# A change to a kernel

A Trainium2 kernel in raw Bass. Each change is traced through the code before it is run; then its result is given, and at the end why.

## The inputs

The reference program's inputs, by name, type and shape:

~~~text
L0_attn_x: float32 [2, 1024, 128]
L0_attn_W_qkv_v: float32 [32, 128]
L0_attn_W_qkv_u: float32 [384, 32]
L0_attn_W_o_v: float32 [32, 128]
L0_attn_W_o_u: float32 [128, 32]
L0_ffn_gate_w: float32 [128, 32]
L0_ffn_shared_gate_w: float32 [128, 256]
L0_ffn_shared_up_w: float32 [128, 256]
L0_ffn_shared_down_w: float32 [256, 128]
L0_ffn_routed_gate_w: float32 [32, 128, 256]
L0_ffn_routed_up_w: float32 [32, 128, 256]
L0_ffn_routed_down_w: float32 [32, 256, 128]
~~~

## The kernel

This version passes the check below. Parts that the changes do not touch are left out, as marked.

~~~python
from contextlib import ExitStack
import concourse.bass as bass
from concourse import mybir
F32 = mybir.dt.float32
BF16 = mybir.dt.bfloat16
I32 = mybir.dt.int32
U32 = mybir.dt.uint32
ALU = mybir.AluOpType
ACT = mybir.ActivationFunctionType
AX_X = mybir.AxisListType.X
P = 128
BANK = 512
TILES = 16
QUADS = TILES // 4
TOKENS = TILES * P
EXPERTS = 32
INNER = 256
WROW = 3 * INNER
PAGE = P // 2
TURNS = EXPERTS
SLOTS = 2 * TURNS * PAGE
assert (TOKENS - 1) // PAGE <= TURNS
ROW = P + 4
NOWHERE = 4 * TOKENS
EPS = 1e-5
RSQRT_SEED = 0x5F3759DF
TWO_BF16_ONES = 0x3F803F80
NEWTON_STEPS = 3
HEADS = 16
HD = 8
SEQ = 1024
GH = 4
GROUPS = 2 * HEADS // GH
UNITS = 2 * GROUPS
CHUNKS = SEQ // P
QW = 512
STEPS = CHUNKS * GH
AHEAD = 8
MBLOCKS = GH * QW // P
STACKS = GROUPS // 2
Q_OF_K = (3, 2, 1)
QK_ROWS = sum(Q_OF_K) * HD
M_ROWS = 3
HALF = P // 2
SCALE = float(HD) ** -0.5
HEAD_OF_STEP = (2, 3, 0, 1)
def max_block(s):
    low_high, pair_of_tile, tile = s % 2, s // 2 % 2, s // 4
    return 2 * low_high + pair_of_tile, tile
def blocks_beside(u, c):
    at = [MBLOCKS * (u + 1) + AHEAD + 2 * c + i for i in range(2)]
    return [j for j in at if j < MBLOCKS * UNITS]
SCORE_BANKS = (4, 5, 7)
O_CHUNK, M_CHUNK = 2, 5
def bank_users():
    users = [("m", 0)]
    for u in range(UNITS):
        for c in range(CHUNKS):
            users += [("score", STEPS * u + GH * c + k) for k in range(GH)]
            if c == O_CHUNK and u:
                users.append(("o", u - 1))
            if c == M_CHUNK and u + 1 < UNITS:
                users.append(("m", u + 1))
    return users + [("o", UNITS - 1)]
USERS = bank_users()
TURN_OF = {user: i for i, user in enumerate(USERS)}
class Tally:
    def __init__(self, sem):
        self.sem, self.base, self.n = sem, 0, 0
    def done(self, ins):
        ins.then_inc(self.sem, 1)
        self.n += 1
        return self.base + self.n
def ring_signals(n, j, r):
    tiles_per_ffn = len(range(r % 4, TURNS, 4))
    return 16 * n * tiles_per_ffn + 4 * (j - r % 4)
def at_least(eng, sem, value):
    if not isinstance(value, int) or value > 0:
        eng.wait_ge(sem, value)
def build(nc, x_in, w_qkv_v, w_qkv_ut, w_o_v, w_o_ut, gate_w, sh_gate, sh_up, sh_down, r_gate, r_up, r_down, out):
    x_view = x_in.rearrange("b (t p) h -> p (b t) h", p=P)
    out_view = out.rearrange("b (t p) h -> p (b t) h", p=P)
    with ExitStack() as ctx:
        def sb(name, shape, dt=F32):
            return ctx.enter_context(nc.sbuf_tensor(name, shape, dt))
        def sem(name):
            return ctx.enter_context(nc.semaphore(name))
        rows_dram = [nc.dram_tensor(f"rows{n}", (SLOTS, ROW), F32, kind="Internal").ap() for n in range(2)]
        y_dram = [nc.dram_tensor(f"y{n}", (TOKENS, P), F32, kind="Internal").ap() for n in range(2)]
        q_dram = nc.dram_tensor("q_parts", (3, P, 2 * SEQ), BF16, kind="Internal").ap()
        k_dram = nc.dram_tensor("k_parts", (3, 2 * P, SEQ), BF16, kind="Internal").ap()
        pair = [ctx.enter_context(nc.psum_tensor(f"pair{i}", [P, 2 * BANK], F32)) for i in range(2)]
        bank = [pair[i // 2][:, i % 2 * BANK:(i % 2 + 1) * BANK] for i in range(4)]
        bank += [ctx.enter_context(nc.psum_tensor(f"bank{i}", [P, BANK], F32))[:, :] for i in range(4, 8)]
# ... lines 95 to 109 left out
        before = sb("before", [P, P], BF16)
# ... lines 111 to 149 left out
        prob = [arena[:, i * BANK:(i + 1) * BANK] for i in range(8)]
# ... lines 151 to 157 left out
        v_grp = [arena2[:, i] for i in range(2)]
# ... lines 159 to 166 left out
        oT = sb("oT", [P, QW])
# ... lines 168 to 232 left out
        prob_ready = sem("prob_ready")
        pv_done = sem("pv_done")
        oT_ready = sem("oT_ready")
# ... lines 236 to 253 left out
        def _(sp):
            for g in range(QUADS):
                sp.dma_start(xres[:, quad(g), :], x_view[:, quad(g), :]).then_inc(x_loaded[g], 16)
            for dst, src in ((gate_sb[:, :], gate_w), (w_sh[:, 0:INNER], sh_gate), (w_sh[:, INNER:2 * INNER], sh_up),
                             (w_sh[:, 2 * INNER:].rearrange("p (c h) -> p c h", c=2), sh_down.rearrange("(c p) h -> p c h", p=P)),
                             (wv_sb[:, :], w_qkv_v), (wut_sb[:, :], w_qkv_ut), (wov_sb[:, :], w_o_v), (wout_sb[:, :], w_o_ut)):
                sp.dma_start(dst, src).then_inc(small_loaded, 16)
            sp.wait_ge(consts_ready, 1)
            sp.dma_start(rows_dram[0].rearrange("(j p) r -> p j r", p=P),
                         empty_row[:, :].unsqueeze(1).broadcast_to([P, TURNS, ROW])).then_inc(prefilled[0], 16)
            w3 = w_exp[:, :].rearrange("p (e w) -> p e w", w=WROW)
            step = EXPERTS // 4
            for e in range(0, EXPERTS, step):
                sp.dma_start(w3[:, e:e + step, 0:INNER], r_gate[e:e + step].rearrange("e h i -> h e i")).then_inc(experts_loaded, 16)
                sp.dma_start(w3[:, e:e + step, INNER:2 * INNER], r_up[e:e + step].rearrange("e h i -> h e i")).then_inc(experts_loaded, 16)
                for c in range(2):
                    sp.dma_start(w3[:, e:e + step, 2 * INNER + c * P:2 * INNER + (c + 1) * P],
                                 r_down[e:e + step, c * P:(c + 1) * P, :].rearrange("e p h -> p e h")).then_inc(experts_loaded, 16)
            def ffn(n):
                sp.wait_ge(scattered, 16 * TILES * (n + 1))
                def load(j, r):
                    at_least(sp, xeT_ps, n * TURNS + j - 3)
                    at_least(sp, ids_done, n * TURNS + j - 3)
                    sp.dma_start(xe[r][:, :], rows_dram[n].rearrange("(s q) r -> s q r", s=2)[:, bass.ds(j * PAGE, PAGE), :]).then_inc(xe_loaded[r], 16)
                    if n == 0:
                        sp.dma_start(rows_dram[1][bass.ds(j * P, P), :], empty_row[:, :]).then_inc(prefilled[1], 16)
                for r in range(4):
                    load(r, r)
                with sp.Fori(1, TURNS // 4) as k:
                    for r in range(4):
                        load(4 * k + r, r)
                for i in range(4):
                    sp.wait_ge(y_stored[i], ring_signals(n + 1, i, i))
                y_view = y_dram[n].rearrange("(t p) h -> p t h", p=P)
                for g in range(QUADS):
                    sp.dma_start(y_back[:, quad(g), :], y_view[:, quad(g), :]).then_inc(y_loaded[g], 16)
            def attention():
                def store_parts(i):
                    b, half = i // 4, i % 2
                    sp.wait_ge(part2_sb, i + 1)
                    if i // 2 % 2:
                        sp.dma_start(k_dram[:, b * P:(b + 1) * P, half * QW:(half + 1) * QW].rearrange("c p t -> p c t"),
                                     part_sb[i % 4]).then_inc(parts_stored[i % 4], 16)
                    else:
                        for c in range(3):
                            dst = q_dram[c, b * HALF:(b + 1) * HALF, half * 2 * QW:(half + 1) * 2 * QW]
                            sp.dma_start(dst.rearrange("r (h t) -> r h t", t=QW), part_sb[i % 4][:, c, :])\
                                .then_inc(parts_stored[i % 4], 16)
                def load_stacks(g):
                    r = g % STACKS
                    for a in range(2):
                        row = HALF * a
                        for part, n in enumerate(Q_OF_K):
                            rows = slice(row, row + n * HD)
                            row += n * HD
                            q = q_dram[0:n, (2 * g + a) * HD:(2 * g + a + 1) * HD, :]
                            k = k_dram[part, (2 * g + a) * 2 * HD:(2 * g + a + 1) * 2 * HD, :].rearrange("(d l) t -> d (l t)", l=2)
                            sp.dma_start(q_stack[r][rows, :, :, :].rearrange("p a l t -> p (a l t)"), q).then_inc(stack_loaded[r], 16)
                            sp.dma_start(k_stack[r][rows, :, :].rearrange("p l t -> p (l t)"),
                                         k.unsqueeze(0).broadcast_to([n, HD, 2 * SEQ])).then_inc(stack_loaded[r], 16)
                def load_m(u):
                    r, half = u // 2 % STACKS, u % 2
                    sp.wait_ge(mT_ready, u + 1)
                    for a in range(2):
                        row = HALF * a + QK_ROWS
                        dst = q_stack[r][row:row + M_ROWS, half, :, :].rearrange("o l t -> o (l t)")
                        src = mT[a * 3 * MBLOCKS // 2:(a + 1) * 3 * MBLOCKS // 2, :]
                        sp.dma_start(dst, src).then_inc(m_loaded[half], 16)
                for i in range(4):
                    store_parts(i)
                sp.wait_ge(stacks_cleared, 1)
                for i in range(4):
                    sp.wait_ge(parts_stored[i], 16 * part_stores(i))
                load_stacks(0)
                load_stacks(1)
                for i in range(4, 8):
                    store_parts(i)
                load_stacks(2)
                load_m(0)
                load_stacks(3)
                for i in range(4):
                    sp.wait_ge(parts_stored[i], 32 * part_stores(i))
                for u in range(1, UNITS):
                    load_m(u)
                    done = (u - 1) // 2
                    if u % 2 and 1 <= done <= STACKS:
                        sp.wait_ge(pv_done, CHUNKS * 2 * done)
                        load_stacks(STACKS + done - 1)
            ffn(0)
            attention()
            ffn(1)
            for g in range(QUADS):
                sp.wait_ge(out_ready, g + 1)
                sp.dma_start(out_view[:, quad(g), :], xres[:, quad(g), :]).then_inc(stored, 16)
            sp.wait_ge(stored, 16 * QUADS)
        @block.gpsimd
        def _(pool):
            own = Tally(pool_own)
            nc.gpsimd.memset(empty_row[:, 0:P], 0.0)
            nc.gpsimd.memset(empty_row[:, P:ROW].bitcast(I32), NOWHERE).then_inc(consts_ready, 1)
            nc.gpsimd.memset(identf[:, :], 0.0)
            nc.gpsimd.memset(identb[:, :], 0.0)
            nc.gpsimd.memset(before[:, :], 1.0)
            nc.gpsimd.memset(onesb[:, :], 1.0)
            nc.gpsimd.memset(zeros[:, :], 0.0)
            nc.gpsimd.memset(spare_to[:, 0:1], 0.0)
            nc.gpsimd.iota(xn[:, :, P:ROW].bitcast(I32), pattern=[[P, TILES], [0, 4]], base=0, channel_multiplier=1)
            nc.gpsimd.iota(slot_tile_i[:, :], pattern=[[0, 1]], base=0, channel_multiplier=PAGE)
            w = own.done(nc.gpsimd.iota(iota_i[:, :], pattern=[[-1, EXPERTS]], base=EXPERTS, channel_multiplier=0))
            pool.wait_ge(pool_own, w)
            nc.gpsimd.affine_select(out=identf[:, :], in_=identf[:, :], compare_op=ALU.not_equal, fill=1.0,
                                    base=0, pattern=[[-1, P]], channel_multiplier=1)
# ... lines 366 to 371 left out
            def clear_stacks():
                pool.wait_ge(xn_ready, QUADS)
                pool.wait_ge(pool_own, own.done(nc.gpsimd.memset(v_all[:, :, :], 1.0)))
                for i in range(STACKS):
                    for top in (HALF // 2, HALF + HALF // 2):
                        w = own.done(nc.gpsimd.memset(k_stack[i][top:top + HALF // 2, :, :].bitcast(I32), TWO_BF16_ONES))
                        pool.wait_ge(pool_own, w)
                pool.sem_inc(stacks_cleared, 1)
            def ffn(n):
                pool.wait_ge(prefilled[n], 16 * (1, TURNS)[n])
                for t in range(TILES):
                    if t % 4 == 0:
                        pool.wait_ge(slots_ready, n * QUADS + t // 4 + 1)
                    nc.gpsimd.indirect_dma_start(
                        rows_dram[n], bass.IndirectOffsetOnAxis(slot_i[:, t:t + 1].bitcast(U32), 0),
                        xn[:, t, :], None).then_inc(scattered, 16)
                def store(j, r):
                    pool.wait_ge(y_done, n * TURNS + j + 1)
                    pool.sem_inc(stores_begun, 1)
                    nc.gpsimd.indirect_dma_start(
                        y_dram[n], bass.IndirectOffsetOnAxis(slot_token[:, r:r + 1].bitcast(U32), 0),
                        yb[r % 4][:, :], None, bounds_check=TOKENS - 1, oob_is_err=False).then_inc(y_stored[r % 4], 16)
                with pool.Fori(0, TURNS // 8) as k:
                    for r in range(8):
                        store(8 * k + r, r)
            def attention():
                pool.wait_ge(xn_ready, QUADS + 1)
                nc.gpsimd.memset(mpart[:, :], 0.0)
                for i in range(2):
                    last = nc.gpsimd.memset(arena2[:, i], 0.0)
                pool.wait_ge(pool_own, own.done(last))
                def values(g, r):
                    src = v_all[:, g, :].rearrange("p (c h d) -> p c h d", c=CHUNKS, h=GH)
                    nc.gpsimd.tensor_copy(v_grp[r][:, :, :, 0:HD + 1], src).then_inc(vgrp_ready, 1)
                def m_parts(u):
                    pool.wait_ge(smax_read, MBLOCKS * (u + 1))
                    at_least(pool, mT_ps, u)
                    m = m_of_heads(rowmax[u % 2][:, :])
                    rest = m_of_heads(mrest[:, :])
                    zero = m_of_heads(zeros[:, 0:MBLOCKS])
                    pool.wait_ge(pool_own, own.done(nc.gpsimd.tensor_tensor(mpart_of(0), zero, m, ALU.subtract)))
                    pool.wait_ge(pool_own, own.done(nc.gpsimd.tensor_tensor(rest, m, mpart_of(0), ALU.add)))
                    pool.wait_ge(pool_own, own.done(nc.gpsimd.tensor_tensor(mpart_of(1), zero, rest, ALU.subtract)))
                    pool.wait_ge(pool_own, own.done(nc.gpsimd.tensor_tensor(rest, rest, mpart_of(1), ALU.add)))
                    nc.gpsimd.tensor_tensor(mpart_of(2), zero, rest, ALU.subtract).then_inc(mparts_ready, 1)
                def rest(i):
                    pool.wait_ge(part0_sb, i + 1)
                    nc.gpsimd.tensor_tensor(rest_sb[i % 2], rest_sb[i % 2], part_sb[i % 4][:, 0, :],
                                            ALU.subtract).then_inc(rest_pool_ready, 1)
                def part2(i):
                    pool.wait_ge(part1_sb, i + 1)
                    nc.gpsimd.tensor_tensor(part_sb[i % 4][:, 2, :], rest_sb[i % 2], part_sb[i % 4][:, 1, :],
                                            ALU.subtract).then_inc(part2_sb, 1)
                for i in range(4):
                    part2(i)
                pool.wait_ge(v_sb, 2)
                values(0, 0)
                values(1, 1)
                for i in (4, 6):
                    rest(i)
                    rest(i + 1)
                    part2(i)
                    part2(i + 1)
                m_parts(0)
                pool.wait_ge(v_act_sb, 2)
                for u in range(1, UNITS):
                    m_parts(u)
                    g = u // 2 + 1
                    if u % 2 == 0 and g < GROUPS:
                        pool.wait_ge(pv_done, CHUNKS * (u - 2 + 2))
                        values(g, g % 2)
            clear_stacks()
            ffn(0)
            attention()
            ffn(1)
        @block.scalar
        def _(act):
            def xnT_out(use, g, b):
                act.wait_ge(xnT_ps, use * QUADS + g + 1)
                nc.scalar.activation(xnT[:, g * BANK:(g + 1) * BANK], b, ACT.Copy).then_inc(xnT_ready, 1)
            def transposed(use, first=0, last=QUADS):
                act.wait_ge(rstd_ready, (1, 2 + first // 2, 4)[use])
                for g in range(first, last + 1):
                    if g < last:
                        t = 4 * g + 3
                        nc.scalar.activation(xn_tile(t), xres[:, t, :], ACT.Identity, scale=rstd[:, t:t + 1],
                                             bias=shift[:, t:t + 1]).then_inc(xn_act_ready, 1)
                    if g > first:
                        xnT_out(use, g - 1, bank[(g - 1) % 2])
            def ffn(n):
                transposed(2 * n, first=n * (QUADS - 1))
                act.wait_ge(top_ready, n + 1)
                nc.scalar.activation(escore[:, :], top[:, :], ACT.Exp, scale=-1.0).then_inc(escore_ready, 1)
                for i in range(2 * QUADS):
                    act.wait_ge(shg_ps, 8 * n + i + 1)
                    at_least(act, shh_sb, 8 * n + i - 1)
                    nc.scalar.activation(silu_sb[i % 2], bank[5 * (i % 2)][:, :], ACT.Silu).then_inc(shsilu_sb, 1)
                base = n * TURNS
                def x_out(j, r):
                    act.wait_ge(xeT_ps, base + j + 1)
                    at_least(act, gu_ps, base + j - 1)
                    nc.scalar.activation(xeT[r % 2][:, :], bank[5 + r % 2][:, 0:P], ACT.Copy).then_inc(xeT_sb, 1)
                def silu(j, r):
                    act.wait_ge(gu_ps, base + j + 1)
                    at_least(act, h_done, base + j - 1)
                    nc.scalar.activation(silu_sb[r % 2][:, 0:INNER], bank[r % 2][:, 0:INNER], ACT.Silu).then_inc(silu_done, 1)
                def y_out(j, r):
                    act.wait_ge(y_ps, base + j + 1)
                    at_least(act, y_stored[r % 4], ring_signals(n, j, r))
                    nc.scalar.activation(yb[r % 4][:, :], bank[(4, 7)[r % 2]][:, 0:P], ACT.Copy).then_inc(y_done, 1)
                act.wait_ge(shh_sb, 8 * (n + 1))
                x_out(0, 0)
                def turn(j, r):
                    if not isinstance(j, int) or j + 1 < TURNS:
                        x_out(j + 1, r + 1)
                    silu(j, r)
                    if not isinstance(j, int) or j >= 3:
                        y_out(j - 3, r + 5)
                for j in range(8):
                    turn(j, j)
                with act.Fori(1, TURNS // 8 - 1) as k:
                    for r in range(8):
                        turn(8 * k + r, r)
                for j in range(TURNS - 8, TURNS):
                    turn(j, j)
                for j in range(TURNS - 3, TURNS):
                    y_out(j, j)
            def attention():
                act.wait_ge(weights_ps, 1)
                for part in range(2):
                    nc.scalar.activation(w_qkv[:, part * P:(part + 1) * P].rearrange("p (g d l) -> p g l d", g=HEADS // 2, l=2),
                                         bank[7][:, part * P:(part + 1) * P].rearrange("p (g l d) -> p g l d", l=2, d=HD), ACT.Copy)
                nc.scalar.activation(w_qkv[:, 2 * P:3 * P], bank[7][:, 2 * P:3 * P], ACT.Copy)
                nc.scalar.activation(w_out[:, :], bank[7][:, 3 * P:4 * P], ACT.Copy).then_inc(weights_sb, 1)
                transposed(1, 0, 2)
                def part0(i):
                    act.wait_ge(qk_ps, i + 1)
                    if i >= 4:
                        act.wait_ge(parts_stored[i % 4], 16 * part_stores(i))
                        act.wait_ge(part2_sb, i - 1)
                        nc.scalar.activation(rest_sb[i % 2], bank[4 + i % 4][:, :], ACT.Copy)
                    nc.scalar.activation(part_sb[i % 4][:, 0, :], bank[4 + i % 4][:, :], ACT.Copy).then_inc(part0_sb, 1)
                def part1(i):
                    if i < 4:
                        act.wait_ge(rest_ready, i + 1)
                    else:
                        act.wait_ge(rest_pool_ready, i - 3)
                    nc.scalar.activation(part_sb[i % 4][:, 1, :], rest_sb[i % 2], ACT.Copy).then_inc(part1_sb, 1)
                part0(0)
                for i in range(1, 4):
# ... lines 522 to 525 left out
                for i in (4, 6):
# ... lines 527 to 529 left out
                    part1(i + 1)
                act.wait_ge(stacks_cleared, 1)
                for i in range(2, 4):
                    act.wait_ge(v_ps, i + 1)
                    src = values_src(i)
                    for g in range(HEADS // GH):
                        ins = nc.scalar.activation(values_dst(i, g), src[:, g], ACT.Copy)
                    ins.then_inc(v_act_sb, 1)
                def m_out(u):
                    act.wait_ge(mT_ps, u + 1)
                    at_least(act, m_loaded[(u - 1) % 2], 32 * ((u + 1) // 2))
                    nc.scalar.activation(mT[:, :], ring_bank("m", u)[0:3 * MBLOCKS, 0:P // 2].bitcast(BF16), ACT.Copy).then_inc(mT_ready, 1)
                def yT_out(g):
                    act.wait_ge(yT_ps, g + 1)
                    nc.scalar.activation(xnT[:, g * BANK:(g + 1) * BANK], bank[3], ACT.Copy).then_inc(yT_ready, 1)
                def unit(u):
                    turns_left = UNITS - u
                    for c in range(CHUNKS):
                        for k in range(GH):
                            i = c * GH + k
                            act.wait_ge(score_ps, STEPS * u + i + 1)
                            at_least(act, pv_done, CHUNKS * u + c - 1)
                            nc.scalar.activation(prob[c % 2 * GH + HEAD_OF_STEP[k]], ring_bank("score", STEPS * u + i), ACT.Exp,
                                                 scale=SCALE).then_inc(prob_ready, 1)
                            if i == 2 and u:
                                sums_out(u - 1)
                            if i == GH * M_CHUNK + 4 and turns_left > 1:
                                m_out(u + 1)
                            if turns_left == 2 and i == 28:
                                yT_out(0)
                            if turns_left == 1 and i in (0, 16):
                                yT_out({0: 1, 16: 2}[i])
                            if turns_left == 1 and i in (24, 28):
                                xnT_out(2, {24: 0, 28: 1}[i], bank[3])
                def sums_out(u):
                    act.wait_ge(pv_done, CHUNKS * (u + 1))
                    at_least(act, o_ps, u)
                    nc.scalar.activation(oT[:, :], bank[6], ACT.Copy).then_inc(oT_ready, 1)
                m_out(0)
                nc.scalar.activation(escore[:, :], top[:, :], ACT.Exp)
                for i in range(4):
                    act.wait_ge(parts_stored[i], 32 * part_stores(i))
                for u in range(UNITS):
                    unit(u)
                xnT_out(2, 2, bank[3])
                sums_out(UNITS - 1)
                yT_out(QUADS - 1)
            ffn(0)
            attention()
            ffn(1)
        @block.vector
        def _(dve):
            own = Tally(dve_own)
            def after(ins):
                dve.wait_ge(dve_own, own.done(ins))
            def add_projection(g):
                rows = xres[:, quad(g), :]
                dve.wait_ge(proj_ps, g + 1)
                return nc.vector.tensor_tensor(rows, rows, bank[0].rearrange("p (t h) -> p t h", h=P), ALU.add)\
                    .then_inc(proj_added, 1)
            def statistics(first, last):
                for t in range(4 * first, 4 * last):
                    ins = nc.vector.bn_stats(stats[:, t, :], xres[:, t, :])
                after(ins)
                for t in range(4 * first, 4 * last):
                    ins = nc.vector.bn_aggr(mv[:, t, :], stats[:, t, :])
                after(ins)
            def inverse_std(first, last):
                tiles = slice(4 * first, 4 * last)
                v, r, h = var[:, tiles], rstd[:, tiles], newton[:, tiles]
                after(nc.vector.tensor_scalar(v, mv[:, tiles, 1], EPS, None, ALU.add))
                after(nc.vector.tensor_scalar(seed[:, tiles], v.bitcast(I32), 1, None, ALU.logical_shift_right))
                after(nc.vector.tensor_scalar(r.bitcast(I32), seed[:, tiles], -1.0, float(RSQRT_SEED), ALU.mult, ALU.add))
                for _ in range(NEWTON_STEPS):
                    after(nc.vector.scalar_tensor_tensor(out=h, in0=r, scalar=-0.5, in1=r, op0=ALU.mult, op1=ALU.mult))
                    after(nc.vector.tensor_tensor(h, h, v, ALU.mult))
                    after(nc.vector.scalar_tensor_tensor(out=r, in0=h, scalar=1.5, in1=r, op0=ALU.add, op1=ALU.mult))
            def rows(g, n):
                for t in range(4 * g, 4 * g + n):
                    ins = nc.vector.tensor_scalar(xn_tile(t), xres[:, t, :], mv[:, t, 0:1], rstd[:, t:t + 1],
                                                  ALU.subtract, ALU.mult)
                ins.then_inc(xn_ready, 1)
            def normalize(use, first=0, last=QUADS):
                if use == 2:
                    first = QUADS - 1
                    add_projection(first)
                    dve.wait_ge(proj_added, QUADS)
                    statistics(first, QUADS)
                elif use:
                    for g in range(first, last):
# ... lines 620 to 653 left out
                def sh_product(i):
                    dve.wait_ge(shsilu_sb, 8 * n + i + 1)
                    at_least(dve, shy_ps, 4 * n + i // 2 - 1)
                    nc.vector.tensor_tensor(h_sh[i // 2 % 2][i % 2], bank[1 + 5 * (i % 2)][:, :], silu_sb[i % 2],
                                            ALU.mult).then_inc(shh_sb, 1)
                def sh_add(q):
                    dve.wait_ge(shy_ps, 4 * n + q + 1)
                    nc.vector.scalar_tensor_tensor(out=xres[:, quad(q), :], in0=bank[7].rearrange("p (t h) -> p t h", h=P),
                                                   scalar=0.5, in1=xres[:, quad(q), :], op0=ALU.mult, op1=ALU.add)\
                        .then_inc(shy_added, 1)
# ... lines 664 to 702 left out
                def hT_out(j, r):
                    dve.wait_ge(hT_ps, base + j + 1)
                    at_least(dve, y_ps, base + j - 1)
                    nc.vector.tensor_copy(hT_sb[r % 2], bank[2 + r % 2][:, 0:INNER]).then_inc(hT_done, 1)
                def product(j, r):
                    dve.wait_ge(silu_done, base + j + 1)
                    at_least(dve, hT_ps, base + j - 1)
                    nc.vector.tensor_tensor(h_sb[r % 2], bank[r % 2][:, INNER:2 * INNER], silu_sb[r % 2][:, 0:INNER],
                                            ALU.mult).then_inc(h_done, 1)
                def ids(j, r):
                    dve.wait_ge(xe_loaded[r % 4], ring_signals(n, j, r) + 16)
                    at_least(dve, y_stored[r % 4], ring_signals(n, j, r) - 16)
                    nc.vector.tensor_copy(slot_token[:, r % 8:r % 8 + 1], xe[r % 4][:, P:P + 1].bitcast(I32)).then_inc(ids_done, 1)
                def turn(j, r):
                    product(j, r)
                    if not isinstance(j, int) or j >= 2:
                        hT_out(j - 2, r)
                    if not isinstance(j, int) or j + 1 < TURNS:
                        ids(j + 1, r + 1)
# ... lines 722 to 731 left out
            def attention():
                normalize(1, 0, 2)
                for i in range(4):
                    dve.wait_ge(part0_sb, i + 1)
                    at_least(dve, part2_sb, i - 1)
                    nc.vector.tensor_tensor(rest_sb[i % 2], bank[4 + i % 4][:, :], part_sb[i % 4][:, 0, :],
                                            ALU.subtract).then_inc(rest_ready, 1)
                dve.wait_ge(stacks_cleared, 1)
                for i in range(2):
                    dve.wait_ge(v_ps, i + 1)
                    src = values_src(i)
                    for g in range(HEADS // GH):
                        ins = nc.vector.tensor_copy(values_dst(i, g), src[:, g])
                    ins.then_inc(v_sb, 1)
                normalize(1, 2, 4)
                def row_max(j):
                    u, (h, t) = j // MBLOCKS, max_block(j % MBLOCKS)
                    dve.wait_ge(smax_ps, j + 1)
                    at_least(dve, mparts_ready, u - 1)
                    m = 4 * h + t
                    nc.vector.tensor_reduce(rowmax[u % 2][:, m:m + 1], pair[j % 2][:, :], AX_X, ALU.max).then_inc(smax_read, 1)
                def store_norm(u):
                    dve.wait_ge(o_ps, u + 1)
                    g, t0 = u // 2, 8 * (u // 8) + 4 * (u % 2)
                    o = ring_bank("o", u).rearrange("p (t h d) -> p t h d", t=4, h=GH)
                    after(nc.vector.reciprocal(rden[:, :, :], o[:, :, :, HD]))
                    at = g % STACKS * GH * HD
                    dst = xn[:, t0:t0 + 4, at:at + GH * HD].rearrange("p t (h d) -> p t h d", d=HD)
                    nc.vector.tensor_tensor(dst, o[:, :, :, 0:HD], rden[:, :, :].unsqueeze(3).broadcast_to([P, 4, GH, HD]),
                                            ALU.mult).then_inc(o_normed, 1)
                def unit(u):
                    for c in range(CHUNKS):
                        blocks = blocks_beside(u, c)
                        for j in blocks[0:1]:
                            row_max(j)
                        if c == O_CHUNK and 0 < u < UNITS - 1:
                            store_norm(u - 1)
                        for j in blocks[1:2]:
                            row_max(j)
                def residual(g):
                    add_projection(g)
                    dve.wait_ge(proj_added, g + 1)
                    statistics(g, g + 1)
                for j in range(MBLOCKS + AHEAD):
                    row_max(j)
                for u in range(UNITS):
                    unit(u)
                residual(0)
                residual(1)
                store_norm(UNITS - 2)
                inverse_std(0, 2)
                rows(0, 4)
                rows(1, 4)
                residual(2)
                inverse_std(2, 3)
                rows(2, 4)
                store_norm(UNITS - 1)
            ffn(0)
            attention()
            ffn(1)
            normalize(3)
        @block.tensor
        def _(pe):
            pe.wait_ge(consts_ready, 2)
            def transpose_rows(use, g, b):
                pe.wait_ge(xn_ready, use * QUADS + g + 1)
                if use < 2:
                    pe.wait_ge(xn_act_ready, use * QUADS + g + 1)
                elif g == QUADS - 1:
                    pe.wait_ge(xn_act_ready, 2 * QUADS + 1)
                for t in range(4):
                    ins = nc.tensor.transpose(b[:, t * P:(t + 1) * P], xn_tile(4 * g + t), identf[:, :])
                ins.then_inc(xnT_ps, 1)
            def logits(n, g):
                if n == 0 and g == 0:
                    pe.wait_ge(small_loaded, 16 * 8)
                pe.wait_ge(xnT_ready, 2 * n * QUADS + g + 1)
                for t in range(4 * g, 4 * g + 4):
                    ins = nc.tensor.matmul(bank[2][:, t * EXPERTS:(t + 1) * EXPERTS], xnT[:, t * P:(t + 1) * P], gate_sb[:, :],
                                           start=True, stop=True)
                if g == QUADS - 1:
                    ins.then_inc(logits_ready, 1)
            def ffn(n):
# ... lines 815 to 823 left out
                def sh_up(i):
                    q, c = i // 2, i % 2
                    at_least(pe, shh_sb, 8 * n + i - 1)
                    for part, b in ((0, bank[5 * c]), (INNER, bank[1 + 5 * c])):
                        ins = nc.tensor.matmul(b[:, :], w_sh[:, part + c * P:part + (c + 1) * P], xnT[:, q * BANK:(q + 1) * BANK],
                                               start=True, stop=True)
                    ins.then_inc(shg_ps, 1)
                def sh_down(q):
                    pe.wait_ge(shh_sb, 8 * n + 2 * q + 2)
                    at_least(pe, shy_added, 4 * n + q)
                    for t in range(4):
                        for c in range(2):
                            ins = nc.tensor.matmul(bank[7][:, t * P:(t + 1) * P], h_sh[q % 2][c][:, t * P:(t + 1) * P],
                                                   w_sh[:, 2 * INNER + c * P:2 * INNER + (c + 1) * P], start=(c == 0), stop=(c == 1))
                    ins.then_inc(shy_ps, 1)
# ... lines 839 to 852 left out
                pe.wait_ge(eid_ready, n + 1)
                nc.tensor.matmul(bank[4][0:1, P:2 * P], eid[:, :], identf[:, :], start=True, stop=True).then_inc(eid_row, 1)
                sh_up(4)
                sh_up(5)
# ... lines 857 to 862 left out
                def x_transpose(j, r):
                    pe.wait_ge(xe_loaded[r % 4], ring_signals(n, j, r) + 16)
                    at_least(pe, xeT_sb, base + j - 1)
                    nc.tensor.transpose(bank[5 + r % 2][:, 0:P], xe[r % 4][:, 0:P], identf[:, :]).then_inc(xeT_ps, 1)
                def weights_of(j, count):
                    _, starts = nc.values_load_multi_w_load_instructions(
                        woff[0:1, bass.ds(j, count)], engines=(mybir.EngineType.PE,), min_val=0, max_val=(EXPERTS - 1) * WROW,
                        skip_runtime_bounds_check_because="VectorE takes the minimum of the expert's number and the last one's")
                    return starts
                def gate_up(j, r, e):
                    pe.wait_ge(xeT_sb, base + j + 1)
                    at_least(pe, h_done, base + j - 1)
                    nc.tensor.matmul(bank[r % 2][0:PAGE, :], xeT[r % 2][:, 0:PAGE], w_exp[:, bass.ds(e, 2 * INNER)],
                                     start=True, stop=True)
                    nc.tensor.matmul(bank[r % 2][PAGE:P, :], xeT[r % 2][:, PAGE:P], w_exp[:, j * WROW:j * WROW + 2 * INNER],
                                     start=True, stop=True).then_inc(gu_ps, 1)
                def h_transpose(j, r):
                    pe.wait_ge(h_done, base + j + 1)
                    at_least(pe, hT_done, base + j - 1)
                    for c in range(2):
                        ins = nc.tensor.transpose(bank[2 + r % 2][:, c * P:(c + 1) * P], h_sb[r % 2][:, c * P:(c + 1) * P], identf[:, :])
                    ins.then_inc(hT_ps, 1)
                def down(j, r, e):
                    pe.wait_ge(hT_done, base + j + 1)
                    at_least(pe, y_done, base + j - 1)
                    for c in range(2):
                        at = 2 * INNER + c * P
                        nc.tensor.matmul(bank[(4, 7)[r % 2]][0:PAGE, 0:P], hT_sb[r % 2][:, c * P:c * P + PAGE],
                                         w_exp[:, bass.ds(e + at, P)], start=(c == 0), stop=(c == 1))
                        ins = nc.tensor.matmul(bank[(4, 7)[r % 2]][PAGE:P, 0:P], hT_sb[r % 2][:, c * P + PAGE:(c + 1) * P],
                                               w_exp[:, j * WROW + at:j * WROW + at + P], start=(c == 0), stop=(c == 1))
                    ins.then_inc(y_ps, 1)
# ... lines 895 to 897 left out
                def turn(j, e_down, e_next):
                    if j >= 2:
                        h_transpose(j - 2, j - 2)
                    if j + 2 < TURNS:
                        x_transpose(j + 2, j + 2)
                    if j >= 3:
                        down(j - 3, j - 3, e_down)
                    gate_up(j + 1, j + 1, e_next)
# ... lines 906 to 919 left out
            def attention():
                pe.wait_ge(y_done, TURNS)
                nc.tensor.matmul(bank[7][:, 0:3 * P], wv_sb[:, :], wut_sb[:, :], start=True, stop=True)
                nc.tensor.matmul(bank[7][:, 3 * P:4 * P], wov_sb[:, :], wout_sb[:, :], start=True, stop=True).then_inc(weights_ps, 1)
                def sequence_rows(b):
                    for g in (2 * b, 2 * b + 1):
                        at_least(pe, xnT_ready, QUADS + g - 1)
                        transpose_rows(1, g, bank[g % 2])
                def project_qk(i):
                    b, qk, half = i // 4, i // 2 % 2, i % 2
                    pe.wait_ge(xnT_ready, QUADS + 2 * b + half + 1)
                    at_least(pe, rest_ready, i - 3)
                    nc.tensor.matmul(bank[4 + i % 4][:, :], w_qkv[:, qk * P:(qk + 1) * P],
                                     xnT[:, (2 * b + half) * BANK:(2 * b + half + 1) * BANK], start=True, stop=True).then_inc(qk_ps, 1)
                def project_v(i):
                    for c in range(4):
                        t = 4 * i + c
                        ins = nc.tensor.matmul(v_bank(i)[:, c * P:(c + 1) * P], xnT[:, t * P:(t + 1) * P],
                                               w_qkv[:, 2 * P:3 * P], start=True, stop=True)
                    ins.then_inc(v_ps, 1)
# ... lines 940 to 949 left out
                def bank_free(kind, i):
                    turn = TURN_OF[kind, i] - 3
                    if turn < 0:
                        return
                    kind, i = USERS[turn]
                    if kind == "score":
                        pe.wait_ge(prob_ready, i + 1)
                    elif kind == "o":
                        pe.wait_ge(o_normed, i + 1)
                    else:
                        pe.wait_ge(mT_ready, i + 1)
                def max_scores(j, part):
                    u, (h, t) = j // MBLOCKS, max_block(j % MBLOCKS)
                    g, half, a, l = u // 2, u % 2, h // 2, h % 2
                    rows, r = slice(HALF * a, HALF * a + QK_ROWS), g % STACKS
                    if part == 0:
                        if j % (2 * MBLOCKS) == 0:
                            pe.wait_ge(stack_loaded[r], 16 * 12 * (g // STACKS + 1))
                        at_least(pe, smax_read, j - 1)
                    ins = nc.tensor.matmul(pair[j % 2][:, part * BANK:(part + 1) * BANK], q_stack[r][rows, half, l, t * P:(t + 1) * P],
                                           k_stack[r][rows, l, part * BANK:(part + 1) * BANK], start=True, stop=True)
                    if part == 1:
                        ins.then_inc(smax_ps, 1)
                def scores(u, c, k):
                    h, r, half = HEAD_OF_STEP[k], u // 2 % STACKS, u % 2
                    a, l = h // 2, h % 2
                    rows = slice(HALF * a, HALF * a + QK_ROWS + M_ROWS)
                    i = STEPS * u + GH * c + k
                    bank_free("score", i)
                    nc.tensor.matmul(ring_bank("score", i), k_stack[r][rows, l, c * P:(c + 1) * P],
                                     q_stack[r][rows, half, l, :], start=True, stop=True).then_inc(score_ps, 1)
                def weigh(u, c):
                    pe.wait_ge(prob_ready, STEPS * u + GH * (c + 1))
                    if c == 0:
                        at_least(pe, oT_ready, u)
                    for h in range(GH):
                        ins = nc.tensor.matmul(bank[6][32 * h:32 * (h + 1), :], v_grp[u // 2 % 2][:, c, h, :], prob[c % 2 * GH + h],
                                               start=(c == 0), stop=(c == CHUNKS - 1))
                    ins.then_inc(pv_done, 1)
                def o_transpose(u):
                    pe.wait_ge(oT_ready, u + 1)
                    bank_free("o", u)
                    for t in range(4):
                        ins = nc.tensor.transpose(ring_bank("o", u)[:, t * P:(t + 1) * P], oT[:, t * P:(t + 1) * P], identf[:, :])
                    ins.then_inc(o_ps, 1)
                def m_transpose(u):
                    pe.wait_ge(mparts_ready, u + 1)
                    bank_free("m", u)
                    nc.tensor.transpose(ring_bank("m", u)[:, 0:P // 2].bitcast(BF16), mpart[:, :], identb[:, :]).then_inc(mT_ps, 1)
                def out_transpose(g):
                    if g >= 2:
                        pe.wait_ge(o_normed, UNITS - QUADS + g + 1)
                    pe.wait_ge(smax_read, UNITS * MBLOCKS)
                    at_least(pe, yT_ready, g)
                    if g == QUADS - 1:
                        pe.wait_ge(xnT_ready, 2 * QUADS + g)
                    for t in range(4):
                        ins = nc.tensor.transpose(bank[3][:, t * P:(t + 1) * P], xn_tile(4 * g + t), identf[:, :])
                    ins.then_inc(yT_ps, 1)
                def project_out(g):
                    pe.wait_ge(yT_ready, g + 1)
                    at_least(pe, proj_added, g)
                    for t in range(4):
                        at = (4 * g + t) * P
                        ins = nc.tensor.matmul(bank[0][:, t * P:(t + 1) * P], xnT[:, at:at + P], w_out[:, :], start=True, stop=True)
                    ins.then_inc(proj_ps, 1)
                def next_norm(g):
                    at_least(pe, yT_ready, QUADS - 1)
                    pe.wait_ge(xnT_ready, 2 * QUADS + g)
                    transpose_rows(2, g, bank[3])
                beside = {(2, 6): [(out_transpose, 0)], (2, 7): [(project_out, 0), (out_transpose, 1)],
                          (1, 0): [(project_out, 1)], (1, 3): [(out_transpose, 2)], (1, 4): [(project_out, 2)],
                          (1, 5): [(next_norm, 0)], (1, 6): [(next_norm, 1)], (1, 7): [(next_norm, 2)]}
                def unit(u):
                    if u % 2 == 0:
                        pe.wait_ge(vgrp_ready, u // 2 + 1)
                    pe.wait_ge(m_loaded[u % 2], 32 * (u // 2 + 1))
                    def beside_scores(blocks, c, first):
                        for part in range(2):
                            for j in blocks:
                                max_scores(j, part)
                            scores(u, c, first + part)
                    for c in range(CHUNKS):
                        blocks = blocks_beside(u, c)
                        beside_scores(blocks[0:1], c, 0)
                        beside_scores(blocks[1:2], c, 2)
                        if c:
                            weigh(u, c - 1)
                        elif u:
                            weigh(u - 1, CHUNKS - 1)
                        if c == O_CHUNK and u:
                            o_transpose(u - 1)
                        if c == M_CHUNK and u + 1 < UNITS:
                            m_transpose(u + 1)
                        for work, quad_done in beside.get((UNITS - u, c), ()):
                            work(quad_done)
                for j in range(MBLOCKS):
                    for part in range(2):
                        max_scores(j, part)
                    if j in (8, 9):
                        pe.wait_ge(part0_sb, j - 1)
                        project_v(j - 6)
                pe.wait_ge(v_act_sb, 2)
                for j in range(MBLOCKS, MBLOCKS + AHEAD):
                    for part in range(2):
                        max_scores(j, part)
                    if j == MBLOCKS + 2:
                        m_transpose(0)
                for u in range(UNITS):
                    unit(u)
                weigh(UNITS - 1, CHUNKS - 1)
                logits(1, 0)
                o_transpose(UNITS - 1)
                logits(1, 1)
                out_transpose(QUADS - 1)
                project_out(QUADS - 1)
                logits(1, 2)
            ffn(0)
            attention()
            ffn(1)
_ORDER = ["x", "w_qkv_v", "w_qkv_ut", "w_o_v", "w_o_ut", "gate_w", "sh_gate", "sh_up", "sh_down", "r_gate", "r_up", "r_down"]
def kernel(L0_attn_x, L0_attn_W_qkv_v, L0_attn_W_qkv_u, L0_attn_W_o_v, L0_attn_W_o_u, L0_ffn_gate_w,
           L0_ffn_shared_gate_w, L0_ffn_shared_up_w, L0_ffn_shared_down_w, L0_ffn_routed_gate_w,
           L0_ffn_routed_up_w, L0_ffn_routed_down_w):
    import numpy as np
    import concourse.bacc as bacc
    from concourse.bass_utils import run_bass_kernel_spmd
    arrays = [L0_attn_x, L0_attn_W_qkv_v, np.asarray(L0_attn_W_qkv_u).T, L0_attn_W_o_v, np.asarray(L0_attn_W_o_u).T,
              L0_ffn_gate_w, L0_ffn_shared_gate_w, L0_ffn_shared_up_w, L0_ffn_shared_down_w, L0_ffn_routed_gate_w,
# ... lines 1079 to 1081 left out
    for name, a in zip(_ORDER, arrays):
        a = np.ascontiguousarray(a)
        given[f"in_{name}"] = a
        args.append(nc.dram_tensor(f"in_{name}", a.shape, mybir.dt.from_np(a.dtype), kind="ExternalInput").ap())
    out = nc.dram_tensor("out", given["in_x"].shape, F32, kind="ExternalOutput").ap()
# ... lines 1087 to 1089 left out
~~~

## The check

Each version is built for the chip and then run in the instruction-level simulator with its race detector on. The run must end, and the outputs must be finite and agree with the reference within bounds. A version can fail by a data race, a semaphore race, a deadlock, NaN or inf, wrong values, a read of memory that it has not written, or a refusal by the build. The simulator fills memory that was never written with NaN and refuses most reads of bytes that still belong to an earlier tile.

## Change 1, to the kernel above

~~~diff
--- before.py
+++ after.py
@@ -34,6 +34,8 @@
 UNITS = 2 * GROUPS
 CHUNKS = SEQ // P
 QW = 512
+PARTS = 2
+WEIGHED = QW // PARTS
 STEPS = CHUNKS * GH
 AHEAD = 8
 MBLOCKS = GH * QW // P
@@ -551,9 +553,9 @@
                             at_least(act, pv_done, CHUNKS * u + c - 1)
                             nc.scalar.activation(prob[c % 2 * GH + HEAD_OF_STEP[k]], ring_bank("score", STEPS * u + i), ACT.Exp,
                                                  scale=SCALE).then_inc(prob_ready, 1)
-                            if i == 2 and u:
+                            if i == 3 and u:
                                 sums_out(u - 1)
-                            if i == GH * M_CHUNK + 4 and turns_left > 1:
+                            if i == GH * M_CHUNK + 3 and turns_left > 1:
                                 m_out(u + 1)
                             if turns_left == 2 and i == 28:
                                 yT_out(0)
@@ -762,12 +764,10 @@
                 def unit(u):
                     for c in range(CHUNKS):
                         blocks = blocks_beside(u, c)
-                        for j in blocks[0:1]:
+                        for j in blocks:
                             row_max(j)
                         if c == O_CHUNK and 0 < u < UNITS - 1:
                             store_norm(u - 1)
-                        for j in blocks[1:2]:
-                            row_max(j)
                 def residual(g):
                     add_projection(g)
                     dve.wait_ge(proj_added, g + 1)
@@ -978,14 +978,18 @@
                     bank_free("score", i)
                     nc.tensor.matmul(ring_bank("score", i), k_stack[r][rows, l, c * P:(c + 1) * P],
                                      q_stack[r][rows, half, l, :], start=True, stop=True).then_inc(score_ps, 1)
-                def weigh(u, c):
-                    pe.wait_ge(prob_ready, STEPS * u + GH * (c + 1))
-                    if c == 0:
-                        at_least(pe, oT_ready, u)
+                def weigh(u, c, w):
+                    cols = slice(w * WEIGHED, (w + 1) * WEIGHED)
+                    if w == 0:
+                        pe.wait_ge(prob_ready, STEPS * u + GH * (c + 1))
+                        if c == 0:
+                            at_least(pe, oT_ready, u)
                     for h in range(GH):
-                        ins = nc.tensor.matmul(bank[6][32 * h:32 * (h + 1), :], v_grp[u // 2 % 2][:, c, h, :], prob[c % 2 * GH + h],
-                                               start=(c == 0), stop=(c == CHUNKS - 1))
-                    ins.then_inc(pv_done, 1)
+                        ins = nc.tensor.matmul(bank[6][32 * h:32 * (h + 1), cols], v_grp[u // 2 % 2][:, c, h, :],
+                                               prob[c % 2 * GH + h][:, cols], start=(c == 0 and w == 0),
+                                               stop=(c == CHUNKS - 1 and w == PARTS - 1))
+                    if w == PARTS - 1:
+                        ins.then_inc(pv_done, 1)
                 def o_transpose(u):
                     pe.wait_ge(oT_ready, u + 1)
                     bank_free("o", u)
@@ -1024,19 +1028,19 @@
                     if u % 2 == 0:
                         pe.wait_ge(vgrp_ready, u // 2 + 1)
                     pe.wait_ge(m_loaded[u % 2], 32 * (u // 2 + 1))
-                    def beside_scores(blocks, c, first):
-                        for part in range(2):
-                            for j in blocks:
-                                max_scores(j, part)
-                            scores(u, c, first + part)
                     for c in range(CHUNKS):
                         blocks = blocks_beside(u, c)
-                        beside_scores(blocks[0:1], c, 0)
-                        beside_scores(blocks[1:2], c, 2)
-                        if c:
-                            weigh(u, c - 1)
-                        elif u:
-                            weigh(u - 1, CHUNKS - 1)
+                        weighed = (u, c - 1) if c else (u - 1, CHUNKS - 1)
+                        for w in range(PARTS):
+                            for part in range(2):
+                                for j in blocks[w:w + 1]:
+                                    max_scores(j, part)
+                                scores(u, c, 2 * w + part)
+                            if c != 1 and weighed[0] >= 0:
+                                weigh(*weighed, w)
+                        if c == 1:
+                            for w in range(PARTS):
+                                weigh(*weighed, w)
                         if c == O_CHUNK and u:
                             o_transpose(u - 1)
                         if c == M_CHUNK and u + 1 < UNITS:
@@ -1057,7 +1061,8 @@
                         m_transpose(0)
                 for u in range(UNITS):
                     unit(u)
-                weigh(UNITS - 1, CHUNKS - 1)
+                for w in range(PARTS):
+                    weigh(UNITS - 1, CHUNKS - 1, w)
                 logits(1, 0)
                 o_transpose(UNITS - 1)
                 logits(1, 1)
~~~

### Trace

**Step 1. The hunks.**
- H1: adds `PARTS = 2`, `WEIGHED = 256`.
- H2 (ScalarE `unit`): `sums_out(u - 1)` moves from after `i == 2` to after `i == 3`; `m_out(u + 1)` from `i == 24` to `i == 23`. Touches `oT`, `mT`, `bank[6]`, `pv_done`, `o_ps`, `oT_ready`, `mT_ps`, `mT_ready`, `m_loaded`.
- H3 (VectorE `unit`): both `row_max` calls precede `store_norm`. Touches `smax_ps`, `smax_read`, `o_ps`, `o_normed`.
- H4 (`weigh`): split into two column halves of `bank[6]`; waits only at `w == 0`, `pv_done` only at `w == 1`; new `start`/`stop`.
- H5 (TensorE `unit`): each half of `weigh` follows two `scores`, except at `c == 1`.
- H6: the final `weigh` is called for both halves.

Constants: `GROUPS` = 8, `UNITS` = 16, `CHUNKS` = 8, `STEPS` = 32, `MBLOCKS` = 16. The definition of `ring_bank` is left out; `bank_free` shows the waits at distance 3 in `USERS`.

**Step 2. Accumulation flags (H4).** At `c == 0`, `w == 0`, head `h` writes partitions `32h:32h+32`, columns 0:256, with `start` true. At `w == 1` it writes columns 256:512 without `start`. Do those add onto the previous unit's sums? The Trainium skill, "PSUM — Partial Sum Buffer", states that the start flag clears the written-bits of the whole 2 KiB bank on the quadrants written, and that a matmul without it overwrites where the bit is clear; it lists this as a working idiom provided the columns are disjoint. They are 0:256 and 256:512. Each head owns a quadrant, so `h = 1` does not clear the bits of `h = 0`. Chunks 1 to 7 find bits set in both halves and add. No other printed matmul starts a group in `bank[6]` inside the unit loop (`SCORE_BANKS = (4, 5, 7)`). The `w == 0` half never carries `stop`; the same page says the last flag has no effect on data. `sums_out` reads after `pv_done >= 8(u + 1)`, after the `stop` matmuls. Values are unchanged.

**Step 3. Operands.** `prob[...][:, cols]` is a 256-column unit-step SBUF slice; the output is 256 fp32, inside one bank, at byte 0 or 1024. No new space is taken.

**Step 4. Count and meaning of `pv_done`.** One increment per chunk remains, 128 in all, on the last matmul of `w == 1`. The Trainium skill, "TensorE: Matmul & The Clock Gate", states that matmuls start and end in program order, so it covers `w == 0` too. All eight matmuls of a chunk write `bank[6]` from the full-row tile, by quadrant. Users besides `sums_out`: ScalarE's `at_least(act, pv_done, 8u + c - 1)` guards the overwrite of `prob` slots read by chunk `c - 2`; GpSimd's `values` waits for `8u` at even `u`; SP waits for `16 * done`. Each still follows complete reads. The `w == 1` half has no wait of its own, but it follows the `w == 0` waits on the same queue, and `prob_ready >= 32u + 4(c + 1)` covers all four heads.

**Step 5. New TensorE order, score against prob.** For `c >= 2`, with base `b = 32u + 4c`: scores `b`, `b+1`, weigh(c−1, 0), scores `b+2`, `b+3`, weigh(c−1, 1). At `u = 3, c = 4`, `b = 112`: weigh(3, 3, 0) needs `prob_ready >= 112`, the exps of chunk 3. Those need scores up to 111 and `pv_done >= 26`, weigh(3, 1), issued at the end of chunk 2. Score 114 needs `prob_ready >= 112`, score 115 needs 113. Exp 112 needs `pv_done >= 27`, weigh(3, 2, 1), issued at the end of chunk 3. All producers come earlier in the queue.

**Step 6. Chunk 0 and `sums_out`.** At `u = 1, c = 0`: weigh(0, 7, 0) needs `prob_ready >= 32`. Score 35 needs exp 32, which needs `pv_done >= 7`, weigh(0, 6) from chunk 7 of unit 0. weigh(0, 7, 1) then makes `pv_done` 8. ScalarE runs exps 32 to 35, then `sums_out(0)` waits `pv_done >= 8`: already issued, needing nothing later than exp 32. In chunk 1, scores 36 to 39 need `prob_ready` 34, 35, 36, 37. The last is exp 36, behind `sums_out(0)`, with `pv_done >= 8` and score 36: reachable. Then weigh(1, 0, 0) waits `oT_ready >= 1` before overwriting `bank[6]`. That wait keeps the ScalarE read and both halves' writes apart. At `u = 0, c = 0`, `weighed[0] = -1` skips; at `c = 1` weigh(0, 0) runs through the `c == 1` branch. `sums_out`'s `o_ps >= u` was produced in chunk 2 of the unit before.

**Step 7. `m_out` at `i == 23`.** `USERS` runs: scores 20–23, m(u+1), scores 24, 25, 26. `m_transpose(u + 1)` follows weigh(u, 4, 1) and needs `bank_free` = exp 21 (`prob_ready >= 32u + 22`) and `mparts_ready >= u + 2`. Could `mparts_ready` depend on anything behind `m_out`? `m_parts(u + 1)` needs `smax_read >= 16(u + 2)`. The blocks of unit `u` start at `16(u + 1) + 8`, so block `16(u + 2) - 1` falls in chunk 3. It also needs `mT_ps >= u + 1` and, from an earlier `values`, `pv_done >= 8u` at most: all earlier. `m_loaded` for `load_m(u)` was already required at the top of TensorE's `unit(u)`. Score 24 waits exp 22, score 25 exp 23, score 26 `mT_ready`; weigh(u, 5, 0) between them needs exp 23, which precedes `m_out`. No cycle, and `m_out`'s own waits travel with it.

**Step 8. VectorE order (H3).** At `c == 2`: `row_max(j0)`, `row_max(j1)`, `store_norm(u - 1)`. Both `smax_ps` increments come in chunk 2 before `o_transpose(u - 1)`. In chunk 3, `max_scores(j0 + 2)` needs `smax_read >= j0 + 1`, and `max_scores(j1 + 2)` needs `row_max(j1)`, now earlier. Score 14 waits `o_normed >= u`; `store_norm` needs only `o_ps >= u`. `o_transpose` needs `oT_ready >= u` and exp 9, whose `pv_done >= 8u + 1` comes from the `c == 1` branch. `row_max` reads `pair`, `store_norm` the ring bank, each under its own semaphore.

**Step 9. Last units.** `store_norm(14)` is deferred behind `residual(0)`, `residual(1)`. At `u = 15`, score 14 (chunk 3) waits `o_normed >= 15`; `project_out(1)` came at chunk 0, needing `yT_out(1)` after exp `i == 0`. At `u = 14`, `yT_out(0)` follows exp 28 and needs `out_transpose(0)` from the end of chunk 6. At `u = 15`, `yT_out(2)` follows exp 16; weigh(15, 3, 0) needs only exp 15, and `out_transpose(2)` ends chunk 3. `xnT_out` after exps 24 and 28 needs `next_norm(0)`, `(1)` at the ends of chunks 5 and 6; the weighs before them need exps up to 19 and 23. After the loop, `xnT_out(2, 2)` needs `next_norm(2)`, `sums_out(15)` needs `pv_done >= 128` from H6's `w = 1`, which needs `prob_ready >= 512`. Consistent.

**Step 10. Weighing.** No cycle, unguarded access or changed count was found. The riskiest new access is the `w == 1` write to `bank[6][..., 256:512]` at `c == 0` without `start`. It is closed by `start=(c == 0 and w == 0)` clearing the bank's bits per quadrant, which the simulator follows, and by `at_least(pe, oT_ready, u)` ahead of it. The version is expected to pass.

Verdict before the run: it passes the check (chance of passing: 82 in 100).

### Result

The version passed the check. It also gave the right result on a Trainium2 chip.

## Why change 1 passed

A near version failed with a data race:

~~~text
PsumBankConflict: PSUM bank conflict (core 0): Activation READ(bank6) and the earlier PE WRITE(bank6) both use PSUM bank 6, partitions 0-31, and nothing orders them: the earlier instruction is PE instruction #626 and engine Activation is only synchronized with PE instructions through #621.
Prior Instruction I-6823 :  PE Matmult out=[dt.float32@bank6_set+256:[[512, 32], [1, 256]]] in=[dt.float32@arena_set+2304:[[4096, 128], [1, 256]], dt.float32@arena2_set+896:[[2048, 128], [1, 32]]] start_tensor_calc=False stop_tensor_calc=True tile_size=(128, 32) tile_position=(0, 0) 
[cut]
~~~

From that version to this one (the hunks that bear on the fault; 4 others are left out):

~~~diff
--- before.py
+++ after.py
@@ -551,9 +551,9 @@
                             i = c * GH + k
                             act.wait_ge(score_ps, STEPS * u + i + 1)
-                            at_least(act, pv_done, PARTS * (CHUNKS * u + c - 1))
+                            at_least(act, pv_done, CHUNKS * u + c - 1)
                             nc.scalar.activation(prob[c % 2 * GH + HEAD_OF_STEP[k]], ring_bank("score", STEPS * u + i), ACT.Exp,
                                                  scale=SCALE).then_inc(prob_ready, 1)
-                            if c == 0 and k % 2 and u:
-                                sums_out(u - 1, k // 2)
+                            if i == 3 and u:
+                                sums_out(u - 1)
                             if i == GH * M_CHUNK + 3 and turns_left > 1:
                                 m_out(u + 1)
@@ -564,9 +564,8 @@
                             if turns_left == 1 and i in (24, 28):
                                 xnT_out(2, {24: 0, 28: 1}[i], bank[3])
-                def sums_out(u, w):
-                    cols = slice(w * WEIGHED, (w + 1) * WEIGHED)
-                    act.wait_ge(pv_done, PARTS * CHUNKS * (u + 1) - PARTS + 1 + w)
+                def sums_out(u):
+                    act.wait_ge(pv_done, CHUNKS * (u + 1))
                     at_least(act, o_ps, u)
-                    nc.scalar.activation(oT[:, cols], bank[6][:, cols], ACT.Copy).then_inc(oT_ready, 1)
+                    nc.scalar.activation(oT[:, :], bank[6], ACT.Copy).then_inc(oT_ready, 1)
                 m_out(0)
                 nc.scalar.activation(escore[:, :], top[:, :], ACT.Exp)
@@ -985,12 +983,14 @@
                     if w == 0:
                         pe.wait_ge(prob_ready, STEPS * u + GH * (c + 1))
-                    if c == 0:
-                        at_least(pe, oT_ready, PARTS * (u - 1) + 1 + w if u else 0)
+                        if c == 0:
+                            at_least(pe, oT_ready, u)
                     for h in range(GH):
                         ins = nc.tensor.matmul(bank[6][32 * h:32 * (h + 1), cols], v_grp[u // 2 % 2][:, c, h, :],
-                                               prob[c % 2 * GH + h][:, cols], start=(c == 0 and w == 0), stop=(c == CHUNKS - 1))
-                    ins.then_inc(pv_done, 1)
+                                               prob[c % 2 * GH + h][:, cols], start=(c == 0 and w == 0),
+                                               stop=(c == CHUNKS - 1 and w == PARTS - 1))
+                    if w == PARTS - 1:
+                        ins.then_inc(pv_done, 1)
                 def o_transpose(u):
-                    pe.wait_ge(oT_ready, PARTS * (u + 1))
+                    pe.wait_ge(oT_ready, u + 1)
                     bank_free("o", u)
                     for t in range(4):
~~~

The easiest place to break is the evacuation of `bank[6]` once `weigh` is split into column halves. The Trainium skill, "PSUM — Partial Sum Buffer", states the rule: two engines on one bank and quadrant collide even at disjoint columns, so the guard goes by bank, not by address.

This version keeps one signal per chunk, `if w == PARTS - 1: ins.then_inc(pv_done, 1)`, and `sums_out` waits `pv_done >= CHUNKS * (u + 1)` before reading the whole bank. Both halves have then finished. `at_least(pe, oT_ready, u)` at `c == 0`, `w == 0` holds the next unit's writes back.

The near version signalled per half and waited `PARTS * CHUNKS * (u + 1) - PARTS + 1 + w`. For `u = 0`, `w = 0` that is 15, reached after the first half of chunk 7; the second half makes 16. ScalarE read columns 0:256 with nothing ordering it after TensorE's write of 256:512. The message fits: I-6823 writes `bank6_set+256`, 256 columns, partitions 0-31, `stop_tensor_calc=True`, so `w == 1`, `h == 0`, last chunk. The reader's line is cut; it is likely `sums_out(u - 1, 0)`. Message and skill page agree, and by that page the overlap can corrupt data on the chip (not run for the near version).

The trace in hindsight. The forecast was right. Steps 4 and 6 decided it: `pv_done` rises on the last `w == 1` matmul, so `sums_out(0)` at 8 follows both halves. The trace named the missing `start` as riskiest (Step 10, argued in Step 2); the result settles that idiom, on the chip too, while the near failure lay in the bank guard.

Step 5: "`pv_done >= 26`, weigh(3, 1)" is the wait of chunk 3's exps, 24 + 3 − 1 = 26, correct.

Steps 2, 5 to 9 took `ring_bank` as following `SCORE_BANKS` and `USERS`; its definition is left out, as Step 1 said. The trace never stated the bank-and-quadrant collision rule.

To carry over. When a PSUM accumulation is split into column halves of one bank, check that the evacuating engine waits for the last matmul of every half, and that the next writer waits for the evacuation: disjoint columns in one bank and quadrant do not keep two engines apart.
